# A change to a kernel

A Trainium2 kernel in raw Bass. Each change is traced through the code before it is run; then its result is given, and at the end why.

## The inputs

The reference program's inputs, by name, type and shape:

~~~text
x: float32 [5120, 64]
adj: float32 [5120, 5120]
L0_gnn_W_u: float32 [64, 64]
L0_gnn_diag_u: float32 [2048]
L0_gnn_par_u: float32 [2]
L0_gnn_W_i: float32 [64, 64]
L0_gnn_diag_i: float32 [3072]
L0_gnn_par_i: float32 [2]
L0_gnn_ln_gamma: float32 [64]
L0_gnn_ln_beta: float32 [64]
L1_gnn_W0: float32 [64, 64]
L1_gnn_b0: float32 [64]
L1_gnn_W1: float32 [64, 64]
L1_gnn_b1: float32 [64]
L1_gnn_W2: float32 [64, 64]
L1_gnn_b2: float32 [64]
L2_gnn_t: float32 [1]
L3_gnn_W: float32 [64, 128]
~~~

## The kernel

This version passes the check below.

~~~python
import concourse.bass as bass
from concourse import mybir
from contextlib import ExitStack
N = 5120
D = 64
P = 128
C = 512
NC = N // C
TC = C // P
NT = N // P
USERS = 2048
EPS = 1e-5
SLOTS = 8
BLOCK = TC * C
THIS, NEXT, BOTH, TURN = 0, 1, 2, 3
SWEEPS = 7
UP, DOWN = list(range(NC)), list(range(NC))[::-1]
ORDER = {0: UP, 1: UP, 2: DOWN, 3: UP, 4: DOWN, 5: UP, 6: [0, 9, 1, 8, 2, 7, 3, 6, 5, 4]}
MATRIX = {0: "A", 1: "A", 2: "W", 3: "W", 4: "W", 5: "A", 6: "A", 7: None}
LAG = {1: 2, 2: 4, 3: 4, 4: 2, 5: 4, 6: 0}
LAG_SQUARE = 2
SETTLED = 3
SETTLED_END = NC - 1
EARLY = (5, 6, 7, 8, 9)
EARLY_LOADS = {(4, 3): 5, (5, 3): 6, (6, 5): 7, (7, 5): 8, (8, 5): 9}
KEPT_LOADS = {(0, 3): 0, (0, 4): 1, (0, 6): 2, (1, 1): 3, (1, 4): 4, (2, 3): 5, (3, 3): 6, (4, 3): 7, (5, 3): 8, (6, 3): 9}
W_USER, W_ITEM, W_L1_0, W_L1_1, W_L1_2, W_SELF, W_NEIGH = range(7)
PROJECT = {2: W_L1_0, 3: W_L1_1, 4: W_L1_2, 6: W_NEIGH}
V_GAMMA, V_BETA, V_B0, V_B1, V_B2 = range(5)
OPERAND = {0: 0, 1: 2, 2: 0, 3: 1, 4: 2, 5: 1, 6: 0, 7: 2}
RESIDUAL = {1: 1, 4: 0, 5: 1, 6: 0}
X_BUF = 1
def blocks_of(s):
    order = ORDER[s]
    for k, i in enumerate(order):
        done, ahead = order[:k], order[k + 1:]
        if s == 0:
            js = list(range(NC))
        elif s == 1:
            js = [i] + ahead[::-1] + done
        elif s < SWEEPS - 1:
            js = [i] + done
        else:
            js = list(range(i, NC))
        yield k, i, js, done if 0 < s < SWEEPS - 1 else []
def plan():
    steps, bufs, issue, turns = [], [], [], []
    def add(s, k, i, j, part, source, buf=None, turn=None, squared=False):
        steps.append(dict(sweep=s, I=i, J=j, part=part, n=s * NC + k, source=source, buf=buf, turn=turn,
                          squared=squared))
        q = len(steps) - 1
        if buf is not None:
            bufs[buf]["last"] = q
            bufs[buf].setdefault("use", q)
            of = bufs[buf].get("of")
            if of is not None:
                bufs[of]["last"] = max(bufs[of].get("last", 0), q)
    def load(s, i, j):
        bufs.append(dict(kind="load", s=s, I=i, J=j))
        issue.append(("slot", len(bufs) - 1))
        return len(bufs) - 1
    early = {}
    for k, i, js, _ in blocks_of(0):
        turned = [i] + ([0] if i in EARLY else [])
        natural = [j for j in js if j not in turned]
        waiting = []
        for at, j in enumerate(natural):
            buf = load(0, i, j)
            if (k, at) in KEPT_LOADS:
                issue.append(("kept", KEPT_LOADS[k, at]))
            if (k, at) in EARLY_LOADS:
                col = EARLY_LOADS[k, at]
                early[col] = load(1, 0, col)
            add(0, k, i, j, THIS, "slot", buf)
            if at in (1, 4) and turned:
                j = turned.pop(0)
                turns.append(dict(I=j, J=i, buf=None if j == i else early[i]))
                turn = len(turns) - 1
                turns[turn]["step"] = len(steps)
                add(0, k, i, j, TURN, "kept" if j == i else "slot", turns[turn]["buf"], turn)
                waiting.append((at + 2, j, turn))
            if waiting and waiting[0][0] == at:
                _, j, turn = waiting.pop(0)
                add(0, k, i, j, THIS, "turned", turn=turn)
    for s in range(1, SWEEPS):
        this_w, next_w = MATRIX[s] == "W", MATRIX[s + 1] == "W"
        lag, at = [], 0
        def due():
            while lag and at >= lag[0][0]:
                lag.pop(0)[1]()
        for k, i, js, shared in blocks_of(s):
            for j in js:
                kept = i == j
                if s == 1 and i == 0 and j in early:
                    own = early[j]
                else:
                    own = None if kept else load(s, i, j)
                here = "kept" if kept else "slot"
                both = j in shared and this_w == next_w and SETTLED <= k < SETTLED_END
                next_first = j in shared and this_w and not next_w and SETTLED <= k < SETTLED_END
                if both:
                    add(s, k, i, j, BOTH, here, own, squared=this_w)
                elif next_first:
                    add(s, k, i, j, NEXT, here, own)
                    lag.append((at + LAG_SQUARE, lambda k=k, i=i, j=j, own=own: add(s, k, i, j, THIS, "slot", own, squared=True)))
                else:
                    this = own
                    if this_w and not (own is not None and next_w):
                        bufs.append(dict(kind="square", of=own, I=i))
                        this = len(bufs) - 1
                    if SETTLED <= k < SETTLED_END and this_w and not next_w:
                        lag.append((at + LAG_SQUARE, lambda k=k, i=i, j=j, this=this: add(s, k, i, j, THIS, "slot", this, squared=True)))
                    else:
                        add(s, k, i, j, THIS, "slot" if this is not None else here, this, squared=this_w)
                    if j in shared:
                        lag.append((at + LAG[s], lambda k=k, i=i, j=j, own=own: add(s, k, i, j, NEXT, "slot", own, squared=next_w)))
                due()
                at += 1
        at += NC * NC
        due()
    ends = {}
    for q, st in enumerate(steps):
        if st["part"] != TURN:
            for part in ((THIS, NEXT) if st["part"] == BOTH else (st["part"],)):
                ends.setdefault((st["n"], part), [q, q])[1] = q
    held = [None] * SLOTS
    loads = [0] * SLOTS
    for k, b in enumerate(bufs):
        slot = min(range(SLOTS), key=lambda q: -1 if held[q] is None else bufs[held[q]]["last"])
        b["slot"], b["before"] = slot, held[slot]
        assert b["before"] is None or bufs[b["before"]]["last"] < b["use"]
        held[slot] = k
        loads[slot] += b["kind"] == "load"
        b["loads"] = loads[slot]
    return steps, bufs, issue, turns, ends
def layers_kernel(nc, out, Anat, At, x, weights, vecs, diag, par, eye):
    f32 = mybir.dt.float32
    ALU = mybir.AluOpType
    ACT = mybir.ActivationFunctionType
    AX = mybir.AxisListType
    steps, bufs, issue, turns, ends = plan()
    n_chunks = SWEEPS * NC
    squares, square_of = [], {}
    for k, st in enumerate(steps):
        buf = st["buf"]
        if st["squared"] and buf not in square_of:
            square_of[buf] = len(squares)
            if bufs[buf]["kind"] == "square":
                squares.append((bufs[buf]["of"], st["I"], buf, None))
            else:
                before = [q for q in range(k) if steps[q]["buf"] == buf]
                squares.append((buf, None, buf, before[-1] if before else None))
    def row_chunk(n):
        return ORDER[n // NC][n % NC]
    def result_of(s, i):
        return s * NC + ORDER[s].index(i)
    def needs(st):
        if st["part"] == TURN:
            return -1
        s = st["sweep"] - (st["part"] == THIS)
        return result_of(s, st["J"]) if s >= 0 else -1
    project_after = {}
    for n in range(n_chunks):
        k = ends[n, THIS][1]
        if k + 1 < len(steps) and needs(steps[k + 1]) != n:
            k += 1
        project_after.setdefault(k, []).append(n)
    this_end = {ends[n, THIS][1]: n for n in range(n_chunks)}
    next_end = {q[1]: n for (n, part), q in ends.items() if part == NEXT}
    next_number = {n: m for m, (_, n) in enumerate(sorted(next_end.items()))}
    save_after = {max(k, ends[n, THIS][1]): n for k, n in next_end.items()}
    both_chunk = {st["n"] for st in steps if st["part"] == BOTH}
    rowsum_number = {k: q for q, k in enumerate(k for k, st in enumerate(steps) if st["sweep"] == 0 and st["source"] == "slot" and st["part"] == THIS)}
    rowsum_of_buf = {steps[k]["buf"]: q for k, q in rowsum_number.items()}
    turned_use = {st["turn"]: k for k, st in enumerate(steps) if st["source"] == "turned"}
    def halves(s):
        t, x = OPERAND[s], OPERAND[s + 1]
        low, high = slice(0, D), slice(D, P)
        assert abs(t - x) == 1
        return (t, low, high) if t < x else (x, high, low)
    ctx = ExitStack()
    with ctx:
        def sb(name, shape):
            return ctx.enter_context(nc.sbuf_tensor(name, shape, f32))
        def ps(name, shape):
            return ctx.enter_context(nc.psum_tensor(name, shape, f32))
        def sem(name):
            return ctx.enter_context(nc.semaphore(name))
        slot_sb = [sb(f"slot{q}", [P, TC, C]) for q in range(SLOTS)]
        diag_sb = [sb(f"diagonal{i}", [P, TC, C]) for i in range(NC)]
        feats = sb("features", [P, NT, 3, D])
        feat = [feats[:, :, q, :] for q in range(3)]
        partial = sb("partial", [P, NC, C])
        acc_sb = [sb(f"acc_sb{q}", [P, C]) for q in range(2)]
        w_sb = sb("weights_sb", [P, 7, D])
        v_sb = sb("vectors_sb", [P, 5, D])
        dg_sb = sb("row_scale", [P, NT])
        par_sb = sb("par_sb", [P, 4])
        pp_sb = sb("par_product", [P, 2])
        eye_sb = sb("eye_sb", [P, P])
        spare = sb("rowsums_then_x3T", [P, C])
        rowsum = spare[:, 0:NC * NT].rearrange("p (c t) -> p c t", c=NC)
        rdeg = sb("rdeg", [P, NT])
        h0 = sb("work0", [P, TC, D])
        h1 = sb("work1", [P, TC, D])
        h2 = sb("work2", [P, TC, D])
        s4 = sb("row_sum", [P, TC])
        v4 = sb("row_square_sum", [P, TC])
        r4 = sb("row_rstd", [P, TC])
        minus_half = sb("minus_half", [P, TC])
        xT_sb = partial[0:D, :, :].rearrange("p c n -> p (c n)")
        turned_sb = [partial[:, q * TC:(q + 1) * TC, :] for q in range(2)]
        x3T = spare[0:D, :]
        acc = [ps(f"acc{q}", [P, C]) for q in range(2)]
        acc_next = [ps(f"acc_next{q}", [P, C]) for q in range(2)]
        nat = [ps(f"nat{q}", [P, 2, TC, D]) for q in range(2)]
        nat_halves = [b[:].rearrange("p a t d -> p (a t d)").rearrange("p (t e) -> p t e", t=TC) for b in nat]
        tr = [ps(f"transposed{q}", [P, C]) for q in range(2)]
        turn_banks = [acc_next[0], acc_next[1], tr[0], tr[1]]
        slot_loaded = [sem(f"slot{q}_loaded") for q in range(SLOTS)]
        diag_loaded = [sem(f"diagonal{i}_loaded") for i in range(NC)]
        inputs_loaded = sem("inputs_loaded")
        x_loaded = sem("x_loaded")
        x_transposed = sem("x_transposed")
        xT_copied = sem("xT_copied")
        steps_done = sem("steps_done")
        squares_done = sem("squares_done")
        rowsums_done = sem("rowsums_done")
        dense_done = sem("dense_done")
        e_ready = sem("e_ready")
        acc_copied = sem("acc_copied")
        partial_saved = sem("partial_saved")
        projected = sem("projected")
        x_ready = sem("x_ready")
        var_ready = sem("var_ready")
        rstd_ready = sem("rstd_ready")
        exponent_ready = sem("exponent_ready")
        turn_row_done = sem("turn_row_done")
        turn_row_copied = sem("turn_row_copied")
        x3_transposed = sem("x3_transposed")
        x3T_copied = sem("x3T_copied")
        dve_step = sem("dve_step")
        out_stored = sem("out_stored")
        N_INPUTS = 6
        def bcast4(ap):
            return ap.unsqueeze(2).to_broadcast([P, TC, D])
        def vec4(v):
            return v_sb[:, v, :].unsqueeze(1).to_broadcast([P, TC, D])
        dense_banks = [acc[0][:], acc[1][:], nat[0][:].rearrange("p a t d -> p (a t d)"),
                       nat[1][:].rearrange("p a t d -> p (a t d)"), acc_next[0][:]]
        block = ctx.enter_context(nc.Block())
        @block.sync
        def _(sp):
            sp.dma_start(feat[X_BUF], x).then_inc(x_loaded, 16)
            sp.dma_start(eye_sb[:], eye).then_inc(inputs_loaded, 16)
            sp.dma_start(w_sb[0:D], weights).then_inc(inputs_loaded, 16)
            sp.dma_start(w_sb[D:P], weights).then_inc(inputs_loaded, 16)
            sp.dma_start(v_sb[:], vecs).then_inc(inputs_loaded, 16)
            sp.dma_start(dg_sb[:], diag).then_inc(inputs_loaded, 16)
            sp.dma_start(par_sb[:], par).then_inc(inputs_loaded, 16)
            for what, k in issue:
                if what == "kept":
                    sp.dma_start(diag_sb[k][:], At[k, k]).then_inc(diag_loaded[k], 16)
                    continue
                b = bufs[k]
                if b["before"] is not None:
                    sp.wait_ge(steps_done, bufs[b["before"]]["last"] + 1)
                    if b["before"] in rowsum_of_buf:
                        sp.wait_ge(rowsums_done, rowsum_of_buf[b["before"]] + 1)
                source = Anat if b["s"] == 0 else At
                sp.dma_start(slot_sb[b["slot"]][:], source[b["I"], b["J"]]).then_inc(slot_loaded[b["slot"]], 16)
        @block.scalar
        def _(act):
            for g in range(NT // 8):
                for h in range(2):
                    act.wait_ge(x_transposed, 2 * g + h + 1)
                    nc.scalar.copy(xT_sb[:, (2 * g + h) * C:(2 * g + h + 1) * C], turn_banks[(2 * g + h) % 4][0:D, :]).then_inc(xT_copied, 1)
            for t in range(len(turns)):
                if t >= 2:
                    act.wait_ge(steps_done, turned_use[t - 2] + 1)
                for r in range(TC):
                    if r < TC - 1:
                        act.wait_ge(turn_row_done, t * (TC - 1) + r + 1)
                    else:
                        act.wait_ge(steps_done, turns[t]["step"] + 1)
                    tile = turns[t]["I"] * TC + r
                    nc.scalar.activation(turned_sb[t % 2][:, r, :], turn_banks[r][:], ACT.Copy,
                                         accum_out=rowsum[:, turns[t]["J"], tile:tile + 1]).then_inc(turn_row_copied, 1)
            for src, diag_i, dst, before in squares:
                if src is None:
                    act.wait_ge(diag_loaded[diag_i], 16)
                    source = diag_sb[diag_i]
                else:
                    act.wait_ge(slot_loaded[bufs[src]["slot"]], 16 * bufs[src]["loads"])
                    source = slot_sb[bufs[src]["slot"]]
                if before is not None:
                    act.wait_ge(steps_done, before + 1)
                if dst != src:
                    act.wait_ge(steps_done, bufs[bufs[dst]["before"]]["last"] + 1)
                nc.scalar.activation(slot_sb[bufs[dst]["slot"]][:], source[:], ACT.Square).then_inc(squares_done, 1)
            for c, i in enumerate(ORDER[SWEEPS - 1]):
                act.wait_ge(x_ready, (SWEEPS - 1) * NC + c + 1)
                act.dma_start(out[:, i * TC:(i + 1) * TC, :], feat[OPERAND[SWEEPS]][:, i * TC:(i + 1) * TC, :]).then_inc(out_stored, 16)
            act.wait_ge(out_stored, 16 * NC)
        @block.gpsimd
        def _(pool):
            nc.gpsimd.memset(minus_half[:], -0.5).then_inc(exponent_ready, 1)
            pool.wait_ge(exponent_ready, 1)
            for k in range(5 * NC):
                pool.wait_ge(var_ready, k + 1)
                nc.gpsimd.tensor_tensor(r4[:], v4[:], minus_half[:], ALU.pow).then_inc(rstd_ready, 1)
        @block.tensor
        def _(pe):
            pe.wait_ge(inputs_loaded, 16 * N_INPUTS)
            pe.wait_ge(x_loaded, 16)
            for c in range(NC):
                if c >= 4:
                    pe.wait_ge(xT_copied, c - 3)
                for q in range(TC):
                    last = nc.tensor.transpose(turn_banks[c % 4][0:D, q * P:(q + 1) * P], feat[X_BUF][:, c * TC + q, :], eye_sb[:])
                last.then_inc(x_transposed, 1)
            for g in range(NT // 8):
                pe.wait_ge(xT_copied, 2 * g + 2)
                for q in range(8):
                    t = 8 * g + q
                    w = W_USER if t < USERS // P else W_ITEM
                    last = nc.tensor.matmul(dense_banks[g][:, q * D:(q + 1) * D], xT_sb[:, t * P:(t + 1) * P],
                                            w_sb[0:D, w, :], start=True, stop=True)
                last.then_inc(dense_done, 1)
            pe.wait_ge(e_ready, NT // 8)
            known = 0
            for k, st in enumerate(steps):
                s, n, part = st["sweep"], st["n"], st["part"]
                first = [p for p in (THIS, NEXT) if ends.get((n, p), (None,))[0] == k]
                if needs(st) + 1 > known:
                    known = needs(st) + 1
                    pe.wait_ge(x_ready, known)
                if st["source"] == "kept":
                    pe.wait_ge(diag_loaded[st["J"]], 16)
                    a = diag_sb[st["J"]]
                elif st["source"] == "turned":
                    pe.wait_ge(turn_row_copied, (st["turn"] + 1) * TC)
                    a = turned_sb[st["turn"] % 2]
                else:
                    b = bufs[st["buf"]]
                    a = slot_sb[b["slot"]]
                    if st["squared"]:
                        pe.wait_ge(squares_done, square_of[st["buf"]] + 1)
                    else:
                        pe.wait_ge(slot_loaded[b["slot"]], 16 * b["loads"])
                if part == TURN:
                    for r in range(TC):
                        if st["turn"] > 0:
                            pe.wait_ge(turn_row_copied, (st["turn"] - 1) * TC + r + 1)
                        for q in range(TC):
                            last = nc.tensor.transpose(turn_banks[r][:, q * P:(q + 1) * P], a[:, q, r * P:(r + 1) * P], eye_sb[:])
                        if r < TC - 1:
                            last.then_inc(turn_row_done, 1)
                if THIS in first and n >= 2:
                    pe.wait_ge(acc_copied, n - 1)
                if NEXT in first:
                    m = next_number[n]
                    if m >= 2:
                        pe.wait_ge(partial_saved, m - 1)
                if part == BOTH:
                    low, _, _ = halves(s)
                    bank = acc_next[next_number[n] % 2]
                    for q in range(TC):
                        last = nc.tensor.matmul(bank[:], feats[:, st["J"] * TC + q, low:low + 2, :].rearrange("p b d -> p (b d)"), a[:, q, :],
                                                start=NEXT in first and q == 0, stop=q == TC - 1 and next_end.get(k) == n)
                elif part in (THIS, NEXT):
                    bank = acc[n % 2] if part == THIS else acc_next[next_number[n] % 2]
                    x_op = feat[OPERAND[s + part]]
                    ends_here = (this_end if part == THIS else next_end).get(k) == n
                    if part == THIS and n in both_chunk:
                        ends_here = True
                    for q in range(TC):
                        half = slice(D * (q % 2), D * (q % 2) + D)
                        last = nc.tensor.matmul(bank[half, :], x_op[:, st["J"] * TC + q, :], a[:, q, :],
                                                start=part in first and q < 2, stop=ends_here and q >= 2)
                last.then_inc(steps_done, 1)
                if s == SWEEPS - 1 and THIS in first:
                    if n > (SWEEPS - 1) * NC:
                        pe.wait_ge(x3T_copied, n - (SWEEPS - 1) * NC)
                    for q in range(TC):
                        last = nc.tensor.transpose(tr[0][0:D, q * P:(q + 1) * P], feat[OPERAND[s]][:, st["I"] * TC + q, :], eye_sb[:])
                    last.then_inc(x3_transposed, 1)
                for m in project_after.get(k, []):
                    ms = m // NC
                    pe.wait_ge(acc_copied, m + 1)
                    if m >= 2:
                        pe.wait_ge(x_ready, m - 1)
                    for q in range(TC):
                        rows_q = acc_sb[m % 2][:, q * P:(q + 1) * P]
                        if ms in PROJECT:
                            last = nc.tensor.matmul(nat[m % 2][:, 0, q, :], rows_q, w_sb[:, PROJECT[ms], :], start=True, stop=True)
                        else:
                            last = nc.tensor.transpose(nat_halves[m % 2][:, q, :], rows_q, eye_sb[:])
                    if ms == SWEEPS - 1:
                        mc = m - (SWEEPS - 1) * NC
                        pe.wait_ge(x3T_copied, mc + 1)
                        for q in range(TC):
                            last = nc.tensor.matmul(nat[m % 2][:, 1, q, :], x3T[:, q * P:(q + 1) * P],
                                                    w_sb[0:D, W_SELF, :], start=True, stop=True)
                    last.then_inc(projected, 1)
        @block.vector
        def _(dve):
            chain = [0]
            norms = [0]
            def link(ins):
                chain[0] += 1
                ins.then_inc(dve_step, 1)
                dve.wait_ge(dve_step, chain[0])
            V = nc.vector
            def centre(src):
                link(V.tensor_reduce(s4[:], src, AX.X, ALU.add))
                link(V.scalar_tensor_tensor(h1[:], bcast4(s4[:]), -1.0 / D, src, ALU.mult, ALU.add))
                link(V.tensor_tensor(h2[:], h1[:], h1[:], ALU.mult))
                norms[0] += 1
                link(V.tensor_reduce(s4[:], h2[:], AX.X, ALU.add))
                V.tensor_scalar(v4[:], s4[:], D * EPS, None, ALU.add).then_inc(var_ready, 1)
                dve.wait_ge(rstd_ready, norms[0])
            def normed(dst):
                return V.scalar_tensor_tensor(dst, h1[:], float(D) ** 0.5, bcast4(r4[:]), ALU.mult, ALU.mult)
            def finish(n):
                s = n // NC
                i = row_chunk(n)
                rows = slice(i * TC, (i + 1) * TC)
                src = nat[n % 2][:, 0]
                dst = feat[OPERAND[s + 1]][:, rows, :]
                dve.wait_ge(projected, n + 1)
                if s not in PROJECT:
                    both = nat_halves[n % 2].rearrange("p t (h d) -> p t d h", h=2)
                if s == 0:
                    last = V.tensor_reduce(dst, both, AX.X, ALU.add)
                elif s == 1:
                    link(V.tensor_reduce(h0[:], both, AX.X, ALU.add))
                    centre(h0[:])
                    link(normed(h0[:]))
                    link(V.tensor_tensor(h0[:], h0[:], vec4(V_GAMMA), ALU.mult))
                    link(V.tensor_tensor(h0[:], h0[:], vec4(V_BETA), ALU.add))
                    link(V.scalar_tensor_tensor(h0[:], feat[RESIDUAL[s]][:, rows, :], 2.0, h0[:], ALU.mult, ALU.add))
                    centre(h0[:])
                    last = normed(dst)
                elif s in (2, 3):
                    last = V.tensor_tensor(dst, src, vec4(V_B0 + s - 2), ALU.add)
                elif s == 4:
                    link(V.tensor_tensor(h0[:], src, vec4(V_B2), ALU.add))
                    link(V.tensor_tensor(h0[:], h0[:], feat[RESIDUAL[s]][:, rows, :], ALU.add))
                    centre(h0[:])
                    last = normed(dst)
                elif s == 5:
                    x2 = feat[RESIDUAL[s]][:, rows, :]
                    link(V.tensor_reduce(h0[:], both, AX.X, ALU.add))
                    link(V.tensor_tensor(h0[:], h0[:], x2, ALU.mult))
                    link(V.tensor_reduce(s4[:], h0[:], AX.X, ALU.add))
                    link(V.tensor_scalar(h2[:], x2, 0.9, 1.0, ALU.mult, ALU.add))
                    link(V.scalar_tensor_tensor(h0[:], bcast4(s4[:]), -0.01, h2[:], ALU.mult, ALU.add))
                    centre(h0[:])
                    last = normed(dst)
                else:
                    link(V.tensor_tensor(h0[:], src, bcast4(rdeg[:, rows]), ALU.mult))
                    link(V.tensor_tensor(h0[:], h0[:], nat[n % 2][:, 1], ALU.add))
                    link(V.tensor_tensor(h0[:], h0[:], feat[RESIDUAL[s]][:, rows, :], ALU.add))
                    centre(h0[:])
                    last = normed(dst)
                last.then_inc(x_ready, 1)
                dve.wait_ge(x_ready, n + 1)
            dve.wait_ge(inputs_loaded, 16 * N_INPUTS)
            link(V.tensor_tensor(pp_sb[:], par_sb[:, 0:4:2], par_sb[:, 1:4:2], ALU.mult))
            UT = USERS // P
            link(V.tensor_scalar(dg_sb[:, 0:UT], dg_sb[:, 0:UT], pp_sb[:, 0:1], None, ALU.mult))
            link(V.tensor_scalar(dg_sb[:, UT:NT], dg_sb[:, UT:NT], pp_sb[:, 1:2], None, ALU.mult))
            for g in range(NT // 8):
                rows = slice(8 * g, 8 * g + 8)
                bank = dense_banks[g].rearrange("p (t d) -> p t d", d=D)
                dve.wait_ge(dense_done, g + 1)
                link(V.tensor_tensor(bank, bank, dg_sb[:, rows].unsqueeze(2).to_broadcast([P, 8, D]), ALU.mult))
                V.tensor_tensor(feat[OPERAND[0]][:, rows, :], bank, feat[X_BUF][:, rows, :], ALU.add).then_inc(e_ready, 1)
            dve.wait_ge(e_ready, NT // 8)
            for k, st in enumerate(steps):
                s, n = st["sweep"], st["n"]
                if k in rowsum_number:
                    b = bufs[st["buf"]]
                    dve.wait_ge(slot_loaded[b["slot"]], 16 * b["loads"])
                    V.tensor_reduce(rowsum[:, st["I"], st["J"] * TC:(st["J"] + 1) * TC], slot_sb[b["slot"]][:], AX.X, ALU.add).then_inc(rowsums_done, 1)
                if this_end.get(k) == n:
                    dve.wait_ge(steps_done, k + 1)
                    if n >= 2:
                        dve.wait_ge(projected, n - 1)
                    copy = acc_sb[n % 2]
                    earlier = result_of(s - 1, row_chunk(n)) if s > 0 else None
                    if earlier in next_number:
                        dve.wait_ge(partial_saved, next_number[earlier] + 1)
                        ins = V.tensor_tensor(copy[:], acc[n % 2][:], partial[:, row_chunk(n), :], ALU.add)
                    else:
                        ins = V.tensor_copy(copy[:], acc[n % 2][:])
                    if n in both_chunk:
                        link(ins)
                        mine = halves(s)[1]
                        ins = V.tensor_tensor(copy[mine, :], copy[mine, :], acc_next[next_number[n] % 2][mine, :], ALU.add)
                    ins.then_inc(acc_copied, 1)
                    dve.wait_ge(acc_copied, n + 1)
                if k in save_after:
                    m_of = save_after[k]
                    m = next_number[m_of]
                    dve.wait_ge(steps_done, k + 1)
                    i = row_chunk(m_of)
                    if m_of in both_chunk:
                        _, mine, others = halves(s)
                        link(V.memset(partial[mine, i, :], 0.0))
                        ins = V.tensor_copy(partial[others, i, :], acc_next[m % 2][others, :])
                    else:
                        ins = V.tensor_copy(partial[:, i, :], acc_next[m % 2][:])
                    ins.then_inc(partial_saved, 1)
                if s == SWEEPS - 1 and ends[n, THIS][0] == k:
                    c = n - (SWEEPS - 1) * NC
                    dve.wait_ge(x3_transposed, c + 1)
                    dve.wait_ge(projected, n)
                    V.tensor_copy(x3T, tr[0][0:D, :]).then_inc(x3T_copied, 1)
                for m in project_after.get(k, []):
                    finish(m)
                if k == ends[NC, THIS][1]:
                    dve.wait_ge(rowsums_done, len(rowsum_number))
                    dve.wait_ge(turn_row_copied, len(turns) * TC)
                    link(V.tensor_reduce(rdeg[:], rowsum.rearrange("p c t -> p t c"), AX.X, ALU.add))
                    link(V.tensor_scalar(rdeg[:], rdeg[:], 1.0, None, ALU.add))
                    link(V.reciprocal(rdeg[:], rdeg[:]))
def kernel(**inputs):
    import numpy as np
    import concourse.bacc as bacc
    from concourse.bass_utils import run_bass_kernel_spmd
    a = {k: np.asarray(v) for k, v in inputs.items()}
    A = a["adj"]
    def blocks(m):
        return np.ascontiguousarray(m.reshape(NC, TC, P, NC, C).transpose(3, 0, 2, 1, 4))
    def tiled(v):
        return np.ascontiguousarray(np.moveaxis(v.reshape(NT, P, *v.shape[1:]), 0, 1))
    L3 = a["L3_gnn_W"]
    weights = np.ascontiguousarray(np.stack([
        a["L0_gnn_W_u"], a["L0_gnn_W_i"], a["L1_gnn_W0"].T, a["L1_gnn_W1"].T, a["L1_gnn_W2"].T,
        L3[:, :D].T, L3[:, D:].T], axis=1))
    vecs = np.ascontiguousarray(np.broadcast_to(np.stack([
        a["L0_gnn_ln_gamma"], a["L0_gnn_ln_beta"], a["L1_gnn_b0"], a["L1_gnn_b1"], a["L1_gnn_b2"]]), (P, 5, D)))
    par = np.ascontiguousarray(np.broadcast_to(np.concatenate([a["L0_gnn_par_u"], a["L0_gnn_par_i"]]), (P, 4)))
    arrays = {
        "A_natural": blocks(A), "A_transposed": blocks(A.T),
        "x": tiled(a["x"]), "weights": weights, "vecs": vecs,
        "diag": tiled(np.concatenate([a["L0_gnn_diag_u"], a["L0_gnn_diag_i"]])), "par": par,
        "eye": np.eye(P, dtype=np.float32),
    }
    nc = bacc.Bacc("TRN2", target_bir_lowering=False, num_devices=1)
    args = [nc.dram_tensor(f"in_{k}", v.shape, mybir.dt.float32, kind="ExternalInput").ap() for k, v in arrays.items()]
    out = nc.dram_tensor("out", (P, NT, D), mybir.dt.float32, kind="ExternalOutput").ap()
    layers_kernel(nc, out, *args)
    r = run_bass_kernel_spmd(nc, [{f"in_{k}": v for k, v in arrays.items()}], core_ids=[0])
    got = r.results[0]["out"]
    return np.ascontiguousarray(np.moveaxis(got, 0, 1)).reshape(N, D)
~~~

## The check

Each version is built for the chip and then run in the instruction-level simulator with its race detector on. The run must end, and the outputs must be finite and agree with the reference within bounds. A version can fail by a data race, a semaphore race, a deadlock, NaN or inf, wrong values, a read of memory that it has not written, or a refusal by the build. The simulator fills memory that was never written with NaN and refuses most reads of bytes that still belong to an earlier tile.

## Change 1, to the kernel above

~~~diff
--- before.py
+++ after.py
@@ -15,15 +15,17 @@
 THIS, NEXT, BOTH, TURN = 0, 1, 2, 3
 SWEEPS = 7
 UP, DOWN = list(range(NC)), list(range(NC))[::-1]
-ORDER = {0: UP, 1: UP, 2: DOWN, 3: UP, 4: DOWN, 5: UP, 6: [0, 9, 1, 8, 2, 7, 3, 6, 5, 4]}
+ORDER = {0: [NC - 1] + UP[:-1], 1: UP, 2: DOWN, 3: UP, 4: DOWN, 5: UP, 6: [0, 9, 1, 8, 2, 7, 3, 6, 5, 4]}
 MATRIX = {0: "A", 1: "A", 2: "W", 3: "W", 4: "W", 5: "A", 6: "A", 7: None}
 LAG = {1: 2, 2: 4, 3: 4, 4: 2, 5: 4, 6: 0}
 LAG_SQUARE = 2
 SETTLED = 3
 SETTLED_END = NC - 1
-EARLY = (5, 6, 7, 8, 9)
-EARLY_LOADS = {(4, 3): 5, (5, 3): 6, (6, 5): 7, (7, 5): 8, (8, 5): 9}
-KEPT_LOADS = {(0, 3): 0, (0, 4): 1, (0, 6): 2, (1, 1): 3, (1, 4): 4, (2, 3): 5, (3, 3): 6, (4, 3): 7, (5, 3): 8, (6, 3): 9}
+EARLY = (5, 6, 7, 8)
+EARLY_LOADS = {(5, 3): 5, (6, 3): 6, (7, 5): 7, (8, 5): 8}
+KEPT_LOADS = {(2, 3): (1,), (2, 6): (2,), (3, 3): (3,), (4, 3): (4,), (5, 3): (5,), (6, 3): (6,), (7, 3): (7,), (8, 3): (8,), (9, 4): (0,)}
+TURN_AT = (1, 7)
+L = NC - 1
 W_USER, W_ITEM, W_L1_0, W_L1_1, W_L1_2, W_SELF, W_NEIGH = range(7)
 PROJECT = {2: W_L1_0, 3: W_L1_1, 4: W_L1_2, 6: W_NEIGH}
 V_GAMMA, V_BETA, V_B0, V_B1, V_B2 = range(5)
@@ -37,7 +39,10 @@
         if s == 0:
             js = list(range(NC))
         elif s == 1:
-            js = [i] + ahead[::-1] + done
+            ahead = ahead[::-1]
+            if k == 0:
+                ahead = ahead[1:4] + ahead[:1] + ahead[4:]
+            js = [i] + [j for j in ahead if j != L] + done
         elif s < SWEEPS - 1:
             js = [i] + done
         else:
@@ -45,9 +50,8 @@
         yield k, i, js, done if 0 < s < SWEEPS - 1 else []
 def plan():
     steps, bufs, issue, turns = [], [], [], []
-    def add(s, k, i, j, part, source, buf=None, turn=None, squared=False):
-        steps.append(dict(sweep=s, I=i, J=j, part=part, n=s * NC + k, source=source, buf=buf, turn=turn,
-                          squared=squared))
+    def add(s, k, i, j, part, source, buf=None, squared=False):
+        steps.append(dict(sweep=s, I=i, J=j, part=part, n=s * NC + k, source=source, buf=buf, squared=squared))
         q = len(steps) - 1
         if buf is not None:
             bufs[buf]["last"] = q
@@ -59,29 +63,56 @@
         bufs.append(dict(kind="load", s=s, I=i, J=j))
         issue.append(("slot", len(bufs) - 1))
         return len(bufs) - 1
-    early = {}
+    def turn(k, i, j, source, buf=None):
+        add(0, k, i, j, TURN, source, buf)
+        bufs.append(dict(kind="turned", turn=len(turns)))
+        turned = len(bufs) - 1
+        turns.append(dict(I=i, J=j, step=len(steps) - 1, buf=turned))
+        return lambda: add(0, k, i, j, THIS, "slot", turned)
+    early, column_last = {}, {}
+    naturals = []
+    pending = None
+    for at in range(NC):
+        issue.append(("column", at))
+        naturals.append(load(0, 0, at))
+        finish = turn(0, L, at, "column" if at < L else "kept")
+        if at < NC - 1:
+            add(0, 1, 0, at, THIS, "slot", naturals[at])
+        if pending:
+            pending()
+        pending = finish
+    pending()
+    add(0, 1, 0, NC - 1, THIS, "slot", naturals[-1])
+    shares = [1, 0] + list(range(2, L))
     for k, i, js, _ in blocks_of(0):
+        if k < 2:
+            continue
         turned = [i] + ([0] if i in EARLY else [])
         natural = [j for j in js if j not in turned]
         waiting = []
         for at, j in enumerate(natural):
             buf = load(0, i, j)
-            if (k, at) in KEPT_LOADS:
-                issue.append(("kept", KEPT_LOADS[k, at]))
+            for what, where in ((("kept", c) for c in KEPT_LOADS.get((k, at), ()))):
+                issue.append((what, where))
             if (k, at) in EARLY_LOADS:
                 col = EARLY_LOADS[k, at]
                 early[col] = load(1, 0, col)
             add(0, k, i, j, THIS, "slot", buf)
-            if at in (1, 4) and turned:
+            if shares and at > 0:
+                row = shares.pop(0)
+                add(0, ORDER[0].index(row), row, L, NEXT, "column")
+                column_last[row] = len(steps) - 1
+            if at in (TURN_AT[k == 2], 4) and turned and (k > 2 or at == TURN_AT[1]):
                 j = turned.pop(0)
-                turns.append(dict(I=j, J=i, buf=None if j == i else early[i]))
-                turn = len(turns) - 1
-                turns[turn]["step"] = len(steps)
-                add(0, k, i, j, TURN, "kept" if j == i else "slot", turns[turn]["buf"], turn)
-                waiting.append((at + 2, j, turn))
+                waiting.append((at + 2, turn(k, i, j, "kept" if j == i else "slot", None if j == i else early[i])))
             if waiting and waiting[0][0] == at:
-                _, j, turn = waiting.pop(0)
-                add(0, k, i, j, THIS, "turned", turn=turn)
+                waiting.pop(0)[1]()
+        for _, step in waiting:
+            step()
+        while k == 2 and shares:
+            row = shares.pop(0)
+            add(0, ORDER[0].index(row), row, L, NEXT, "column")
+            column_last[row] = len(steps) - 1
     for s in range(1, SWEEPS):
         this_w, next_w = MATRIX[s] == "W", MATRIX[s + 1] == "W"
         lag, at = [], 0
@@ -132,14 +163,15 @@
         held[slot] = k
         loads[slot] += b["kind"] == "load"
         b["loads"] = loads[slot]
-    return steps, bufs, issue, turns, ends
+    return steps, bufs, issue, turns, ends, column_last
 def layers_kernel(nc, out, Anat, At, x, weights, vecs, diag, par, eye):
     f32 = mybir.dt.float32
     ALU = mybir.AluOpType
     ACT = mybir.ActivationFunctionType
     AX = mybir.AxisListType
-    steps, bufs, issue, turns, ends = plan()
+    steps, bufs, issue, turns, ends, column_last = plan()
     n_chunks = SWEEPS * NC
+    turn_at_step = {t["step"]: q for q, t in enumerate(turns)}
     squares, square_of = [], {}
     for k, st in enumerate(steps):
         buf = st["buf"]
@@ -168,11 +200,13 @@
     this_end = {ends[n, THIS][1]: n for n in range(n_chunks)}
     next_end = {q[1]: n for (n, part), q in ends.items() if part == NEXT}
     next_number = {n: m for m, (_, n) in enumerate(sorted(next_end.items()))}
-    save_after = {max(k, ends[n, THIS][1]): n for k, n in next_end.items()}
+    save_after = {(k if n < NC else max(k, ends[n, THIS][1])): n for k, n in next_end.items()}
     both_chunk = {st["n"] for st in steps if st["part"] == BOTH}
-    rowsum_number = {k: q for q, k in enumerate(k for k, st in enumerate(steps) if st["sweep"] == 0 and st["source"] == "slot" and st["part"] == THIS)}
+    rowsum_number = {k: q for q, k in enumerate(k for k, st in enumerate(steps) if st["sweep"] == 0 and st["part"] == THIS
+                                                and bufs[st["buf"]]["kind"] == "load")}
     rowsum_of_buf = {steps[k]["buf"]: q for k, q in rowsum_number.items()}
-    turned_use = {st["turn"]: k for k, st in enumerate(steps) if st["source"] == "turned"}
+    def kept_value(i):
+        return 32 if i < L else 16
     def halves(s):
         t, x = OPERAND[s], OPERAND[s + 1]
         low, high = slice(0, D), slice(D, P)
@@ -209,7 +243,6 @@
         r4 = sb("row_rstd", [P, TC])
         minus_half = sb("minus_half", [P, TC])
         xT_sb = partial[0:D, :, :].rearrange("p c n -> p (c n)")
-        turned_sb = [partial[:, q * TC:(q + 1) * TC, :] for q in range(2)]
         x3T = spare[0:D, :]
         acc = [ps(f"acc{q}", [P, C]) for q in range(2)]
         acc_next = [ps(f"acc_next{q}", [P, C]) for q in range(2)]
@@ -259,7 +292,11 @@
             sp.dma_start(dg_sb[:], diag).then_inc(inputs_loaded, 16)
             sp.dma_start(par_sb[:], par).then_inc(inputs_loaded, 16)
             for what, k in issue:
+                if what == "column":
+                    sp.dma_start(diag_sb[k][:], At[k, L]).then_inc(diag_loaded[k], 16)
+                    continue
                 if what == "kept":
+                    sp.wait_ge(steps_done, column_last[k] + 1)
                     sp.dma_start(diag_sb[k][:], At[k, k]).then_inc(diag_loaded[k], 16)
                     continue
                 b = bufs[k]
@@ -275,20 +312,23 @@
                 for h in range(2):
                     act.wait_ge(x_transposed, 2 * g + h + 1)
                     nc.scalar.copy(xT_sb[:, (2 * g + h) * C:(2 * g + h + 1) * C], turn_banks[(2 * g + h) % 4][0:D, :]).then_inc(xT_copied, 1)
-            for t in range(len(turns)):
-                if t >= 2:
-                    act.wait_ge(steps_done, turned_use[t - 2] + 1)
+            for t, turn in enumerate(turns):
+                b = bufs[turn["buf"]]
+                if b["before"] is not None:
+                    act.wait_ge(steps_done, bufs[b["before"]]["last"] + 1)
+                    if b["before"] in rowsum_of_buf:
+                        act.wait_ge(rowsums_done, rowsum_of_buf[b["before"]] + 1)
                 for r in range(TC):
                     if r < TC - 1:
                         act.wait_ge(turn_row_done, t * (TC - 1) + r + 1)
                     else:
-                        act.wait_ge(steps_done, turns[t]["step"] + 1)
-                    tile = turns[t]["I"] * TC + r
-                    nc.scalar.activation(turned_sb[t % 2][:, r, :], turn_banks[r][:], ACT.Copy,
-                                         accum_out=rowsum[:, turns[t]["J"], tile:tile + 1]).then_inc(turn_row_copied, 1)
+                        act.wait_ge(steps_done, turn["step"] + 1)
+                    tile = turn["J"] * TC + r
+                    nc.scalar.activation(slot_sb[b["slot"]][:, r, :], turn_banks[r][:], ACT.Copy,
+                                         accum_out=rowsum[:, turn["I"], tile:tile + 1]).then_inc(turn_row_copied, 1)
             for src, diag_i, dst, before in squares:
                 if src is None:
-                    act.wait_ge(diag_loaded[diag_i], 16)
+                    act.wait_ge(diag_loaded[diag_i], kept_value(diag_i))
                     source = diag_sb[diag_i]
                 else:
                     act.wait_ge(slot_loaded[bufs[src]["slot"]], 16 * bufs[src]["loads"])
@@ -336,22 +376,26 @@
                     known = needs(st) + 1
                     pe.wait_ge(x_ready, known)
                 if st["source"] == "kept":
-                    pe.wait_ge(diag_loaded[st["J"]], 16)
+                    pe.wait_ge(diag_loaded[st["J"]], kept_value(st["J"]))
                     a = diag_sb[st["J"]]
-                elif st["source"] == "turned":
-                    pe.wait_ge(turn_row_copied, (st["turn"] + 1) * TC)
-                    a = turned_sb[st["turn"] % 2]
+                elif st["source"] == "column":
+                    row = st["J"] if part == TURN else st["I"]
+                    pe.wait_ge(diag_loaded[row], 16)
+                    a = diag_sb[row]
                 else:
                     b = bufs[st["buf"]]
                     a = slot_sb[b["slot"]]
                     if st["squared"]:
                         pe.wait_ge(squares_done, square_of[st["buf"]] + 1)
+                    elif b["kind"] == "turned":
+                        pe.wait_ge(turn_row_copied, (b["turn"] + 1) * TC)
                     else:
                         pe.wait_ge(slot_loaded[b["slot"]], 16 * b["loads"])
                 if part == TURN:
                     for r in range(TC):
-                        if st["turn"] > 0:
-                            pe.wait_ge(turn_row_copied, (st["turn"] - 1) * TC + r + 1)
+                        t = turn_at_step[k]
+                        if t > 0:
+                            pe.wait_ge(turn_row_copied, (t - 1) * TC + r + 1)
                         for q in range(TC):
                             last = nc.tensor.transpose(turn_banks[r][:, q * P:(q + 1) * P], a[:, q, r * P:(r + 1) * P], eye_sb[:])
                         if r < TC - 1:
~~~

### Trace

1. The diff, hunk by hunk.
- Constants: row 9 goes first in sweep 0. `EARLY`, `KEPT_LOADS` and the new `TURN_AT = (1, 7)` move loads and turns.
- `blocks_of`: sweep 1 drops column L=9 from `ahead`.
- `plan`: turned tiles become buffers of the 8 slots. Row 9 is built only from turns of `("column", at)` loads. NEXT steps appear in sweep 0, source "column", in banks `acc_next`.
- `save_after`, the rowsum filter and `kept_value` (32 for i<9, else 16).
- `turned_sb` in `partial` is removed.
- SP: column loads into `diag_sb`, later overwritten by kept loads after `column_last`.
- ACT: turned copies go to `slot_sb`, with waits on the previous holder.
- PE: new sources, and `turn_at_step` replaces `st["turn"]`.

2. Indices. `At[I, J]` holds the rows of chunk J of A.T and the columns of chunk I. Sweep 0 needs `Anat[9, j]`, the transpose of `At[j, 9]`. The column load writes `At[k, L]` into `diag_sb[k]`, and `row = st["J"] if part == TURN` picks it. Rowsums go to `rowsum[:, turn["I"], J*TC + r]`, the same place a natural block (I, J) would use. For the NEXT steps `row = st["I"]`, giving `diag_sb[row] = At[row, 9]`, the operand sweep 1 needs with x_9. `needs` returns `result_of(0, 9) = 0`, so PE waits `x_ready >= 1`. Sweep 1 drops column 9 and adds `partial[row]` because `earlier = row + 1` is in `next_number`. Row 9 maps to n=0, which has no NEXT part, and its own js begins with 9. The mathematics closes.

3. Keys. Are `early` entries loaded before use? Row 5 is k=6, loaded at (5,3). Row 6 is k=7, loaded at (6,3). Row 7 is k=8, loaded at (7,5), and row 8 is k=9, loaded at (8,5). All exist at the turn at at=4. Kept 1 is issued at (2,3) and used at at=7 of k=2; kept 2 is issued at (2,6) and used in k=3. Closed.

4. Does overwriting `diag_sb` race? SP waits `steps_done >= column_last[k] + 1`, and the row's TURN as a column came earlier in PE order. Kept 1 waits for the NEXT at at=1, which lies before the issue point. Row 9 has one load and value 16. Users of the second load wait 32. Closed.

5. Slots in the opening phase. Steps run TURN0=0, N0=1, TURN1=2, N1=3, T0=4, TURN2=5, N2=6, T1=7, TURN3=8, N3=9, T2=10, TURN4=11. Buffers are N0,T0,...,N3,T3 in slots 0-7. N4 evicts N0 (last 1) and T4 evicts N1 (last 3), while TURN4 is step 11. ACT's wait for step 3 is met long before, and `rowsum_of_buf` adds the wait for DVE's read. There is no cycle here.

6. PSUM banks. `turn_banks = [acc_next[0], acc_next[1], tr[0], tr[1]]`, so a TURN writes both `acc_next` banks. NEXT steps of sweep 0 also write `acc_next[next_number[n] % 2]`. Formerly no NEXT stood in sweep 0. The order for k=2 (row 1) must be traced. `natural` has 9 entries, at=0..8, and `shares` has 9 rows.
- at=1: natural THIS, NEXT row 1, m=0, bank 0.
- at=2: NEXT row 0, m=1, bank 1.
- at=6: NEXT row 5, m=5, bank 1.
- at=7: natural THIS, NEXT row 6, m=6, bank 0, then TURN, since `TURN_AT[k == 2]` is 7 and `at == TURN_AT[1]`.
- at=8: natural THIS, NEXT row 7, m=7, bank 1.
- Then the turned THIS, then NEXT row 8, m=8, bank 0.

7. Is the first NEXT safe after the earlier turns? Turn 9's consumer waits `turn_row_copied >= 40` before k=2 begins, so ACT has drained all four banks. Closed for m=0 and m=1.

8. Is the TURN of k=2 ordered after DVE has read m=6? NEXT m=6 waits `partial_saved >= 5`, which covers m=0..4 only. It increments `steps_done`. DVE then runs `dve.wait_ge(steps_done, k + 1)` and `V.tensor_copy(partial[:, i, :], acc_next[m % 2][:])`, reading bank 0, and only then increments `partial_saved` to 7.

9. PE goes straight on to the TURN, t=10. Its waits are `diag_loaded[1] >= 32` and, for r=0, `turn_row_copied >= (10 - 1)*4 + 1 = 37`. The latter was met in the opening phase. `needs` returns -1 for TURN. `if NEXT in first` is false, as `first` holds only starts of THIS or NEXT, so no `partial_saved` wait is made. The transpose for r=0 writes `acc_next[0]`, the very bank DVE is about to read.

10. Could another wait imply the save? The kept load waits only for `column_last[1]`, the at=1 step. Loads of SP wait for rowsums of much older buffers, and DVE does the rowsum of the at=7 block before it saves m=6 in any case. Projections of n=0 and n=1 are attached to steps near the start of k=2 or before. Nothing orders DVE's read of m=6 before PE's write. Bank 1 is in the same position: m=5 is guaranteed saved only by `partial_saved >= 6`, which PE first waits for at m=7, after the TURN.

11. The opposite direction. NEXT m=7 writes `acc_next[1]` after one natural step. ACT's read of row r=1 of turn 10 is announced by `turn_row_copied >= 42`, and PE waits for that only at the turned THIS, which follows m=7. That is a second unordered pair, ACT read against PE write. A third: m=8 in bank 0 precedes the TURN of k=3 at at=1, again with no `partial_saved` wait.

12. The PSUM page of the Trainium skill says that a TensorE write and a VectorE read of the same bank and quadrant together are not arbitrated and raise a collision. The order here must come from semaphores, and the needed one is absent.

13. Remaining places. `partial` aliases `xT_sb`, but DVE's saves come after `dense_done` and `e_ready`. `save_after` with `k if n < NC` saves long before the sweep 1 read, and DVE waits `partial_saved` there. The ACT copy into `slot_sb` with `accum_out` keeps its former form.

14. Weighing. The missing order between DVE's save of m=6 and the transpose into `acc_next[0]` exists on every schedule and is met early, in the third chunk of sweep 0. The ACT/PE pair at m=7 follows it. Wrong values could result, but the race detector should meet the unordered access first. No deadlock was found ahead of it. The forecast is a data race.

Verdict before the run: it fails with a data race (chance of passing: 4 in 100).

### Result

The version failed with a data race.

~~~text
PsumBankConflict: PSUM bank conflict (core 0): PE WRITE(acc_next1) and the earlier DVE READ(acc_next1) both use PSUM bank 3, partitions 0-31, and nothing orders them: the earlier instruction is DVE instruction #40 and engine PE is only synchronized with DVE instructions through #38.
Prior Instruction I-6146 : DVE TensorCopy wait:S[steps_done]>=43 out=[dt.float32@partial_set+2560:[[5120, 128], [1, 512]]] in=[dt.float32@acc_next1_set:[[512, 128], [1, 512]]]  update:S[partial_saved]++1
Current Instruction I-2311 :  PE Matmult wait:S[turn_row_copied]>=38 out=[dt.float32@acc_next1_set:[[512, 128], [1, 128]]] in=[dt.float32@eye_sb_set:[[128, 128], [1, 128]], dt.float32@diagonal1_set+128:[[2048, 128], [1, 128]]] start_tensor_calc=True stop_tensor_calc=True is_transpose=True tile_size=(128, 128) tile_position=(0, 0) 
~~~

## Trying a fix

Steps 9 and 10 found it: DVE instruction #40 saves m=5 from `acc_next1`, PE is ordered only through #38, and turn 10's r=1 waits only for `turn_row_copied>=38`. A repair needs both handovers: DVE saves before TURN, and step 11's ACT copies before NEXT.

~~~diff
--- before.py
+++ after.py
@@ -393,4 +393,7 @@
                         pe.wait_ge(slot_loaded[b["slot"]], 16 * b["loads"])
                 if part == TURN:
+                    saves = sum(q < k for q in next_end)
+                    if saves:
+                        pe.wait_ge(partial_saved, saves)
                     for r in range(TC):
                         t = turn_at_step[k]
@@ -404,4 +407,6 @@
                     pe.wait_ge(acc_copied, n - 1)
                 if NEXT in first:
+                    if s == 0:
+                        pe.wait_ge(turn_row_copied, TC * sum(turn["step"] < k for turn in turns))
                     m = next_number[n]
                     if m >= 2:
~~~

Turn 10 now waits for seven saves and turn 11 for nine; m=7 waits for 44 row copies. The three pairs of steps 9 to 11 are thereby ordered. The new risk is a cycle: DVE's saves need only steps before the TURN, and ACT's copies need only turn 10 and an older slot holder, so none is seen. A fault later in the run, which the early stop hid, remains possible. Chance of passing: 87 in 100.

The patched version passed the check.

The run confirms the two added waits on this schedule; neither hunk was run alone, and the patched version was not run on a chip. The patch cures the fault. One wait asks for slightly more than its bank needs: m=7 waits for 44 row copies where `acc_next1` needs 42. "The three pairs of steps 9 to 11" is a miscount: those steps hold four, m=5, m=6, ACT against m=7, and m=8.

## Why change 1 failed

The deciding rule is that two engines on one bank and quadrant need an order; it comes from the message and the PSUM page. Before the change the only wait that guarded a TURN's banks against the reads of an earlier turn was `turn_row_copied`, which was enough, since no NEXT step stood in sweep 0. Change 1 puts NEXT steps there, DVE reads their sums from `acc_next`, and the TURN of k=2 waits for neither the save of m=5 nor that of m=6. The Trainium skill reports wrong read data and an error for overlap, and an overwrite before DVE's read also gives wrong sums, so a chip is exposed to harm.

The trace in hindsight. The forecast was right. Steps 8 to 10 decided it, and step 10 already names the pair that the run reported, m=5 in bank 1.

Step 14 names an order that is truly missing, but it puts first a pair that the run did not report: "The missing order between DVE's save of m=6 and the transpose into `acc_next[0]`". That pair is unordered in the code, but the message does not show it.

Step 11 named two more pairs: ACT's read against m=7, and m=8 against the TURN of k=3. Both are unordered in the failing code, whose run stopped before them. Its words "second" and "third" leave out the m=5 pair that step 10 had already named. In the patched version m=7 waits for turn 10's copies, and the TURN of k=3 waits for nine saves.

To carry over. When a change adds accumulation steps to a phase whose transposes borrow the same PSUM banks, list every reader of each bank and check that the next write by either use is ordered after that reader's completion, by its own wait or through other waits. A wait that lets the next accumulation start may cover only saves two groups back.
